# A change to a kernel

A Trainium2 kernel in raw Bass. Each change is traced through the code before it is run; then its result is given, and at the end why.

## The inputs

From the reference program:

~~~python
kernel_name = 'mk_flamingo_gated_d2_seqx_r4_f535c4'
~~~

The reference program's inputs, by name, type and shape:

~~~text
x: float32 [8, 512, 256]
ctx_1024: float32 [8, 1601, 256]
mask_BxSxS2_ff0: float32 [8, 512, 1601]
mask_1x1xSxS2_if1: int32 [1, 1, 512, 1601]
g_xattn: float32 [2]
g_ffn: float32 [2]
L0_xattn_W_q: float32 [256, 256]
L0_xattn_W_k: float32 [256, 256]
L0_xattn_W_v: float32 [256, 256]
L0_ffn_Wq: float32 [256, 1024]
L0_ffn_bq: float32 [1024]
L0_ffn_Wk: float32 [256, 1024]
L0_ffn_bk: float32 [1024]
L0_ffn_Wv: float32 [256, 1024]
L0_ffn_bv: float32 [1024]
L0_ffn_Wr: float32 [256, 16]
L0_ffn_br: float32 [16]
L0_ffn_Wo: float32 [256, 256]
L0_ffn_bo: float32 [256]
L1_xattn_w_q: float32 [256, 256]
L1_xattn_b_q: float32 [256]
L1_xattn_w_k: float32 [256, 256]
L1_xattn_b_k: float32 [256]
L1_xattn_w_v: float32 [256, 256]
L1_xattn_b_v: float32 [256]
L1_xattn_w_o: float32 [256, 256]
L1_xattn_b_o: float32 [256]
L1_ffn_w_gate: float32 [256, 8]
L1_ffn_b_gate: float32 [8]
L1_ffn_W1: float32 [8, 256, 1024]
L1_ffn_b1: float32 [8, 1024]
L1_ffn_W2: float32 [8, 1024, 256]
L1_ffn_b2: float32 [8, 256]
~~~

## The kernel

This version passes the check below. Parts that the changes do not touch are left out, as marked.

~~~python
from collections import namedtuple
from contextlib import ExitStack
import numpy as np
import concourse.bass as bass
from concourse import mybir
from concourse.bass import IndirectOffsetOnAxis
F32 = mybir.dt.float32
BF16 = mybir.dt.bfloat16
I32 = mybir.dt.int32
U32 = mybir.dt.uint32
ALU = mybir.AluOpType
ACT = mybir.ActivationFunctionType
AX = mybir.AxisListType
B, S, C, D = 8, 512, 1601, 256
P = 128
QT = S // P
KD = D // P
CT = -(-C // P)
# ... lines 19 to 26 left out
HC, DC = 16, 16
GH = 4
NG = HC // GH
# ... lines 30 to 36 left out
UN = CT * GH
NU = NG * UN
RING = 8
NE, FF = 8, 1024
FM = FF // P
TOK = B * S
NT = TOK // P
# ... lines 44 to 47 left out
TE = NT - QT
# ... lines 49 to 52 left out
MB, F0, F1, F2, SB, VB = (0, 1), 2, 3, 4, (5, 6), 7
MB_END = MB + (F0, F1)
MT = (47, 46, 47, 47)
# ... lines 56 to 64 left out
U_SB = [79 + 5 * k + 3 * (k >= 4) for k in range(8)]
U_TB = [U_SB[i // 2] + 6 + 2 * (i % 2) for i in range(16)]
U_PVB, U_OB, U_LC = (U_SB[3] + 11, U_SB[7] + 11), (132, 133), 135
U_QG, U_XC, U_QC = (136, 138), (143, 146), (150, 152)
U_S = [141, 144, 147, 149] + [154 + 12 * t + d for t in range(3) for d in (0, 3, 6, 8)]
U_T = [U_S[4 * t + 3] + 4 + 2 * j for t in range(QT) for j in range(4)]
U_PV = [199 + 13 * c // 10 for c in range(2 * CT)]
N_LO = 6
Plan = namedtuple("Plan", "SC OA LB XB RL K V QB KB VB LA XA SB TB PVB OB LC QG XC QC S T PV wrap ctx")
LOOP = Plan(SC=12, OA=U_OA, LB=U_LB, XB=U_XB, RL=U_RL, K=U_K, V=U_V, QB=U_QB, KB=U_KB, VB=U_VB, LA=U_LA, XA=U_XA,
            SB=U_SB, TB=U_TB, PVB=U_PVB, OB=U_OB, LC=U_LC, QG=U_QG, XC=U_XC, QC=U_QC, S=U_S, T=U_T, PV=U_PV,
            wrap=NU, ctx=170)
O_SB = [111 + 3 * k + 3 * (k >= 4) for k in range(8)]
FIRST = Plan(SC=49, OA=(75, 77), LB=79, XB=(86, 88), RL=92, K=[78, 80, 94, 96, 98, 99, 100, 101],
             V=[79, 81, 82, 90, 93, 95, 97], QB=(104, 105), KB=(106, 107), VB=(108, 109), LA=0, XA=(7, 9),
             SB=O_SB, TB=[O_SB[i // 2] + 6 + 2 * (i % 2) for i in range(16)], PVB=(O_SB[3] + 11, O_SB[7] + 11),
             OB=(150, 151), LC=153, QG=(10, 12), XC=(161, 163), QC=(165, 167),
             S=[14, 15, 16, 17, 18, 19, 20, 21, 26, 27, 28, 29, 34, 35, 36, 37],
             T=[22, 23, 24, 25, 30, 31, 32, 33, 38, 39, 40, 41, 43, 44, 45, 46],
             PV=[48 + c for c in range(2 * CT)], wrap=0, ctx=0)
SECOND = FIRST._replace(LA=100, XA=(112, 115), QG=(153, 155),
                        S=[168, 170, 172, 174] + [178 + 10 * t + d for t in range(3) for d in (0, 2, 4, 6)],
                        T=[178 + 10 * t + 2 * j for t in range(QT) for j in range(4)],
                        PV=[216 + c for c in range(sum(u < NU for u in U_PV))], ctx=180)
W_PIECE, W_ROWS = (186, 218), 222
W_END = 226
class Ticks:
    def __init__(self, sem):
        self.sem, self.base, self.n = sem, 0, 0
    def tick(self):
        self.n += 1
        return self.sem, 1
    def now(self):
        return self.base + self.n
# ... lines 99 to 139 left out
def norm_d(n):
    return 4 * n + 7 if n < B - 2 else 3 * B + n
# ... lines 142 to 144 left out
def flamingo(nc, a):
    ctx_stack = ExitStack()
    with ctx_stack:
        def sem(name):
            return ctx_stack.enter_context(nc.semaphore(name))
        def sb(name, shape, dt):
            return ctx_stack.enter_context(nc.sbuf_tensor(name, shape, dt))
        PS = ctx_stack.enter_context(nc.psum_tensor("PS", [P, 8, 512], F32))
        ident = sb("ident", [P, P], F32)
        identb = sb("identb", [P, P], BF16)
# ... lines 155 to 162 left out
        woC = sb("woC", [P, KD, D], F32)
        bqC = sb("bqC", [P, KD], F32)
        bkC = sb("bkC", [P, KD], F32)
        bvC = sb("bvC", [P, D], F32)
        boB = sb("boB", [P, D], F32)
        boC = sb("boC", [P, D], F32)
        wgD = sb("wgD", [P, KD, NE], F32)
        bgD = sb("bgD", [P, NE], F32)
        tg = sb("tg", [P, 4], F32)
        mhalf = sb("mhalf", [P, QT], F32)
        mflag = sb("mflag", [P, 2], I32)
        expert = sb("expert", [P, NT], F32)
# ... lines 175 to 194 left out
        lg = sb("lg", [P, QT, NE], F32)
        lgd = sb("lgd", [P, QT, NE], F32)
        mx8 = sb("mx8", [P, QT, 8], F32)
        ix8 = sb("ix8", [P, QT, 8], U32)
# ... lines 199 to 247 left out
        xc = take([QT, D], F32)
        xn = take([QT, D], F32)
        xT = take([KD, S], F32)
# ... lines 251 to 254 left out
        ao = take([QT, D], F32)
        aoT = xT
# ... lines 257 to 310 left out
        ld = {n: sem("ld_" + n) for n in ("a", "w", "x", "ctxN", "ctxT", "mk0", "mk1", "mk2", "mk3", "k", "ws", "mT",
                                     "ones")}
        kd_stored = [sem(f"kd_stored{i}") for i in range(2)]
        qd_stored = [sem(f"qd_stored{i}") for i in range(KD)]
        ks_lo = [sem(f"ks_lo{i}") for i in range(2)]
        ks_hi = [sem(f"ks_hi{i}") for i in range(2)]
        qs_loaded = [sem(f"qs_loaded{i}") for i in range(3)]
        m_loaded = sem("m_loaded")
        v_stored = [sem(f"v_stored{i}") for i in range(2)]
        vc_lo, vc_hi = sem("vc_lo"), sem("vc_hi")
        x_stored, n_stored, w_stored = sem("x_stored"), sem("n_stored"), sem("w_stored")
        v_var, g_rstd, v_xn, pe_xT, a_xT = (sem(n) for n in ("v_var", "g_rstd", "v_xn", "pe_xT", "a_xT"))
        pe_qg, a_qg, pe_sA, v_ttr, v_nmA, a_expA, pe_ptA, a_ptA, pe_otA, a_otA, v_rcA, pe_oA, v_oA = (
            sem(n) for n in ("pe_qg", "a_qg", "pe_sA", "v_ttr", "v_nmA", "a_expA", "pe_ptA", "a_ptA", "pe_otA",
                             "a_otA", "v_rcA", "pe_oA", "v_oA"))
        v_ms, pe_rl, v_rm, a_re, v_idx, pe_kp, a_kh, v_kr, g_ks, g_xb = (
            sem(n) for n in ("v_ms", "pe_rl", "v_rm", "a_re", "v_idx", "pe_kp", "a_kh", "v_kr", "g_ks", "g_xb"))
        pe_qB, v_qB, pe_kB, a_kB, pe_vB, a_vB, pe_sB, v_nmB, a_expB, v_pB, pe_tB, a_ptB, pe_pvB, v_otB, pe_oB, v_oB = (
            sem(n) for n in ("pe_qB", "v_qB", "pe_kB", "a_kB", "pe_vB", "a_vB", "pe_sB", "v_nmB", "a_expB", "v_pB",
                             "pe_tB", "a_ptB", "pe_pvB", "v_otB", "pe_oB", "v_oB"))
# ... lines 331 to 338 stand in the diff
            sem(n) for n in ("g_set", "v_set", "pe_set", "a_set", "v_mT", "v_mf"))
        g_late, v_oh, pe_rank, v_tex, v_ohr, v_oht, pe_id, v_id = (
            sem(n) for n in ("g_late", "v_oh", "pe_rank", "v_tex", "v_ohr", "v_oht", "pe_id", "v_id"))
        w1_loaded, w2_loaded = ([sem(f"w{k}_loaded{i}") for i in range(WB)] for k in (1, 2))
        xs_loaded = [sem(f"xs_loaded{i}") for i in range(XB)]
        pe_xsT, v_xsT, pe_h, a_h, pe_y, v_y = (sem(n) for n in ("pe_xsT", "v_xsT", "pe_h", "a_h", "pe_y", "v_y"))
        ys_stored = [sem(f"ys_stored{i}") for i in range(2)]
        v_wt, v_raw, pe_head = sem("v_wt"), sem("v_raw"), sem("pe_head")
        NK, NW = 3, 14
        block = ctx_stack.enter_context(nc.Block())
        @block.sync
        def _(sp):
            k2 = "(k p) n -> p k n"
            sp.dma_start(qgA, a["A_WqWk"].rearrange(k2, p=P)).then_inc(ld["a"], 16)
            for dst, src in (
                    (wkC[:], a["C_WkT"].rearrange(k2, p=P)), (wvC[:], a["C_WvT"].rearrange(k2, p=P)),
                    (bkC[:], a["C_bk"])):
                sp.dma_start(dst, src).then_inc(ld["k"], 16)
            sp.wait_ge(ld["mk1"], 16)
            for dst, src in (
# ... lines 359 to 367 left out
                sp.dma_start(dst, src).then_inc(ld["w"], 16)
            def gather_heads(n):
                sp.wait_ge(v_idx, n + 1)
                sp.nop(nofuse=True)
                _, heads = nc.values_load_multi_w_load_instructions(
# ... lines 373 to 416 left out
            def attend(b, u):
                n = b + 1
                g, v = u // UN, u % UN
                if v == 0:
                    past(sp, pe_st, NU * b + u)
                    if g < NG - 1 and b >= 0:
                        load_k(b, g + 1, 1)
                    elif g == NG - 1 and n < B:
                        load_k(n, 0, 1)
                    if g < 2 and b >= 0:
                        load_q(b, g + 2)
                    elif g == NG - 1 and n < B:
                        load_q(n, 1)
                if u == 3 and b >= 0:
                    past(sp, pe_pv, UN * b)
                    load_v(b, N_LO, CT, vc_hi)
                if v == 30:
                    if g < NG - 2 and b >= 0:
                        sp.wait_ge(pe_st, NU * b + u - 2)
                        load_k(b, g + 2, 0)
                    elif g >= NG - 2 and n < B:
                        past(sp, pe_st, NU * b + u - 2)
                        load_k(n, g + 2 - NG, 0)
                if u == 184 and n < B:
                    past(sp, pe_pv, UN * b + 3 * CT + N_LO)
                    load_v(n, 0, N_LO, vc_lo)
                if v == MT[g] + 1:
                    if g < NG - 1 and b >= 0:
                        copy_m(b, g + 1)
                    elif g == NG - 1 and n < B:
                        copy_m(n, 0)
# ... lines 448 to 527 left out
        def _(pool):
            pool.memset(ident[:], 0.0).then_inc(g_set, 1)
            pool.memset(identb[:], 0.0).then_inc(g_set, 1)
            pool.memset(mhalf[:], -0.5).then_inc(g_set, 1)
            def load_x(n):
                pool.dma_start(xin, a["x"][bass.ds(n, 1)].rearrange("o (t p) n -> p (o t) n", p=P)
                               ).then_inc(ld["x"], 16)
            def load_ctx(n):
                src = a["ctx"][bass.ds(n, 1)].rearrange("o c n -> (o c) n")
                pool.dma_start(ctxN[:, 0:CT - 1, :], src[0:(CT - 1) * P, :].rearrange("(c p) n -> p c n", p=P)
                               ).then_inc(ld["ctxN"], 16)
                pool.dma_start(ctxN[0:CL, CT - 1, :], src[(CT - 1) * P:C, :]).then_inc(ld["ctxN"], 16)
            def load_ctxT(n):
                pool.dma_start(ctxT, a["ctxT"][bass.ds(n, 1)].rearrange("o (k p) c -> p (o k) c", p=P)
                               ).then_inc(ld["ctxT"], 16)
            def load_mask(n, t):
                src = a["A_mask"][bass.ds(n, 1)].rearrange("o q c -> (o q) c")
                pool.dma_start(wA(n, t), src[t * P:(t + 1) * P, :]).then_inc(ld[f"mk{t if n == 0 else t % 2}"], 16)
# ... lines 546 to 550 left out
            for m in (ident, identb):
# ... lines 552 to 558 left out
            def split_k(n, u):
                w = M_CH[u % NCH][1]
                pool.wait_ge(v_kr, 8 * n + u + 1)
                pool.nop(nofuse=True)
                pool.tensor_copy(kp[u % 2][:, 1, 0:w], kr[u % 2][:, 0:w]).then_inc(g_self, 1)
                pool.wait_ge(g_self, 8 * n + u + 1)
                pool.tensor_tensor(kp[u % 2][:, 2, 0:w], kr[u % 2][:, 0:w], kp[u % 2][:, 1, 0:w],
# ... lines 566 to 574 stand in the diff
                pool.wait_ge(v_oB, QT * (b + 1))
                if b:
                    pool.wait_ge(x_stored, 16 * b)
                    pool.wait_ge(v_xn, 4 * norm_d(b - 1) + 4)
                pool.tensor_tensor(xc, xw, boC[:].unsqueeze(1).broadcast_to([P, QT, D]), ALU.add).then_inc(g_xc, 1)
            def prepare(n, u, p):
                if u == p.LB + 3:
                    root(norm_b(n))
                if u == p.XB[0] + 1:
                    pool.wait_ge(v_xn, 4 * norm_b(n) + 4)
                    pool.tensor_tensor(xw, xw, boB[:].unsqueeze(1).broadcast_to([P, QT, D]), ALU.add).then_inc(g_xb, 1)
# ... lines 586 to 681 left out
        def _(act):
# ... lines 683 to 692 left out
            def evac_pa(n, i):
                t, j = i // 4, i % 4
                bank = turn_a_bank(n, i)
# ... lines 696 to 724 left out
            def evac_v(n, i):
                act.wait_ge(pe_vp, VP * n + i + 1)
                past(act, v_stored[i % 2], 16 * ((4, 3)[i % 2] * n + i // 2))
                bank = v_bank(n, i)
# ... lines 729 to 794 left out
            def copy_rows(bb, g):
                act.wait_ge(pe_mT, NG * bb + g + 1)
                act.activation(mrow[:], PS[0:3 * GH, MB[0], 0:S // 2].bitcast(BF16), ACT.Copy).then_inc(a_mrow, 1)
            def evac_o(bb, g):
                act.wait_ge(pe_pv, UN * bb + CT * (g + 1))
                act.activation(oc, PS[:, VB, :], ACT.Copy).then_inc(a_oc, 1)
            def attend(b, u):
                n = b + 1
                g, v = u // UN, u % UN
                if v == MT[g]:
                    if g < NG - 1:
                        copy_rows(b, g + 1)
                    elif n < B:
                        copy_rows(n, 0)
                r = rows(v // GH)
                act.wait_ge(pe_st, NU * b + u + 1)
                past(act, pe_pv, UN * b + (u - RING) // GH + 1)
                act.activation(pr[u % RING][0:r, :], PS[0:r, s_bank(v), :], ACT.Exp).then_inc(a_expC, 1)
                if v == 2 and g:
                    evac_o(b, g - 1)
            for w in range(W_END):
# ... lines 816 to 829 stand in the diff
                        give_out(b, u)
                    if b + 1 < B:
# ... lines 832 to 837 stand in the diff
                for m in range(FM):
                    bank, at = h_place(j, m)
                    act.wait_ge(pe_h, HBK * j + m // (FM // HBK) + 1)
                    act.activation(hT[:, m, :], PS[:, bank, at:at + TS], ACT.Relu,
                                   bias=b1[par][:, m:m + 1]).then_inc(a_h, 1)
            for j in range(ET):
                hidden(j)
        @block.tensor
        def _(pe):
            mm, tr = nc.tensor.matmul, nc.tensor.transpose
            FB = (F0, F1)
            def nothing():
                pass
            pe.wait_ge(ld["a"], 16)
            for m in range(KD):
                for k in range(KD):
                    last = mm(PS[:, m, 0:D], qgA[:, k, m * P:(m + 1) * P], qgA[:, k, D:2 * D],
                              start=k == 0, stop=k == KD - 1)
# ... lines 856 to 861 stand in the diff
                for t in range(QT):
                    last = tr(PS[:, F2, t * P:(t + 1) * P], xn[:, t, k * P:(k + 1) * P], ident[:])
                last.then_inc(pe_xT, 1)
            def project_qg(n, LA, m, piece):
                pe.wait_ge(a_xT, 2 * LA + 2)
                past(pe, v_oB, QT * (n - 1) + 2 * m + 2 if n else 0)
                for k in range(KD):
                    last = mm(PS[:, FB[m], :], gA[:, k, m * P:(m + 1) * P], xT[:, k, :],
# ... lines 870 to 873 left out
            def score_a(n, i, piece):
                t, (c0, w) = i // 4, A_CH[i % 4]
                if i < 2:
                    pe.wait_ge(a_qg, 2 * n + 2)
                    pe.wait_ge(ld["ctxT"], 16 * (n + 1))
# ... lines 879 to 1032 left out
            def project_q(n, LC, m, piece):
                pe.wait_ge(a_xT, 2 * LC + 2)
                if n == 0:
                    pe.wait_ge(a_qg, 4)
                elif n + 1 < B:
                    pe.wait_ge(v_ttr, 16 * n + m + 19)
                else:
                    pe.wait_ge(v_oB, QT * n + 2 * m + 2)
                for k in range(KD):
                    last = mm(PS[:, FB[m], :], wqC[:, k, m * P:(m + 1) * P], xT[:, k, :],
                              start=k == 0, stop=k == KD - 1)
                    if k == 0:
                        piece()
# ... lines 1046 to 1052 stand in the diff
                        pe.wait_ge(a_xT, 2 * norm_c(B - 1) + 2)
                    else:
                        pe.wait_ge(v_lg, B - 1)
                else:
                    pe.wait_ge(a_aT, 2 * e + 1)
                for t in range(QT):
                    last = tr(PS[:, F2, t * P:(t + 1) * P], ao[:, t, k * P:(k + 1) * P], ident[:])
                last.then_inc(pe_aT, 1)
            def out_c(e, j, piece):
                if j == 0:
                    pe.wait_ge(a_aT, 2 * e + 2)
                else:
                    pe.wait_ge(v_oC, QT * e + 2)
                for t in (2 * j, 2 * j + 1):
                    for k in range(KD):
                        last = mm(PS[:, F2, t % 2 * D:(t % 2 + 1) * D], aoT[:, k, t * P:(t + 1) * P], woC[:, k, :],
# ... lines 1069 to 1071 left out
                last.then_inc(pe_oC, 1)
            def gate(LD, piece):
                pe.wait_ge(a_xT, 2 * LD + 2)
# ... lines 1075 to 1080 left out
                last.then_inc(pe_gate, 1)
            def project_v(n, i, piece):
                if n == 0:
                    pe.wait_ge(ld["k"], 16 * NK)
# ... lines 1085 to 1184 left out
            def scores_c(bb, g, i, with_mask):
# ... lines 1186 to 1195 left out
                bank = ring[i % len(ring)]
# ... lines 1197 to 1211 left out
            def scores_t(b, g, v, with_mask):
# ... lines 1213 to 1218 left out
                bank = s_bank(v)
# ... lines 1220 to 1224 left out
            def values_c(bb, g, c):
                if c == 0:
                    past(pe, v_ao, NG * bb + g)
                if g == 0 and c == 0:
                    pe.wait_ge(vc_lo, 16 * (bb + 1))
                if g == 0 and c == N_LO:
                    pe.wait_ge(vc_hi, 16 * (bb + 1))
                pe.wait_ge(a_expC, NU * bb + UN * g + GH * (c + 1))
                r = rows(c)
                for h in range(GH):
                    last = mm(PS[32 * h:32 * h + DC + 1, VB, :], vc[0:r, c, g * GH + h, :],
                              pr[(UN * g + GH * c + h) % RING][0:r, :], start=c == 0, stop=c == CT - 1)
                last.then_inc(pe_pv, 1)
            def transpose_o(bb, g):
                pe.wait_ge(a_oc, NG * bb + g + 1)
                for t in range(QT):
                    last = tr(PS[:, VB, t * P:(t + 1) * P], oc[:, t * P:(t + 1) * P], ident[:])
                last.then_inc(pe_oT, 1)
# ... lines 1243 to 1247 left out
            def step(b, u, with_mask):
                g, v = u // UN, u % UN
                nb, ng, ahead = ahead_of(b, u)
                if v == MT[g] and 0 <= nb < B:
                    transpose_m(nb, ng)
                if 0 <= b < B:
                    scores_t(b, g, v, with_mask)
                todo = iter(ahead)
                def piece():
                    for i in todo:
                        scores_c(nb, ng, i, with_mask)
                        break
                piece()
                if 0 <= b < B:
                    if v == 2 and g:
                        values_c(b, g - 1, CT - 1)
                    if v == 4 and g:
                        transpose_o(b, g - 1)
                    if v >= 7 and v % GH == GH - 1:
                        values_c(b, g, v // GH - 1)
                        piece()
                if b >= 1 and u == 2:
                    values_c(b - 1, NG - 1, CT - 1)
                if b >= 1 and u == 4:
                    transpose_o(b - 1, NG - 1)
                if b >= 1:
                    give_out(b, u, piece)
                if 0 <= b + 1 < B:
                    prepare(b + 1, u, LOOP, piece)
                if b + 2 < B:
                    start_next(b + 2, u, LOOP, piece)
                if b == B - 1 and u == 163:
                    pe.wait_ge(v_oh, 1)
                    ohf = oh[:, 0:TE, :].rearrange("p t e -> p (t e)")
                    mm(PS[:, F2, 0:TE * NE], lt, ohf, start=True, stop=True).then_inc(pe_rank, 1)
# ... lines 1283 to 1289 stand in the diff
                if W_PIECE[0] <= w < W_PIECE[1]:
                    for i in (2 * (w - W_PIECE[0]), 2 * (w - W_PIECE[0]) + 1):
                        scores_c(0, 0, i, with_mask)
                if w == W_ROWS:
                    transpose_m(0, 0)
            def attend(with_mask):
                for w in range(W_PIECE[0], W_END):
                    open_step(w, with_mask)
                for b in range(B):
                    for u in range(NU):
                        step(b, u, with_mask)
            for w in range(W_PIECE[0]):
                open_step(w)
            pe.wait_ge(v_mf, 1)
            masked = pe.value_load(mflag[0:1, 0:1], min_val=0, max_val=1)
            pe.wait_ge(ld["ones"], 32)
            with pe.If(masked != 0):
# ... lines 1307 to 1314 stand in the diff
                    last = mm(PS[:, 0, t * NE:(t + 1) * NE], lt if i == t else onesD, oh[:, TE + i, :],
                              start=i == 0, stop=i == t)
# ... lines 1317 to 1323 stand in the diff
                    pe.wait_ge(v_oht, 5)
                for k in range(2):
                    last = mm(PS[:, 1, 0:NJ], ohr[k][:, i, :], oht[:, i, :], start=i == 0 and k == 0,
                              stop=i == NT - 1 and k == 1)
            last.then_inc(pe_id, 1)
            pe.wait_ge(v_raw, 1)
            mm(PS[:, 2, 0:NJ], row0, raw, start=True, stop=True).then_inc(pe_head, 1)
            def turn_rows(j):
# ... lines 1332 to 1334 left out
                for kk in range(KD):
                    for t in range(NH):
                        last = tr(PS[:, j % 2, kk * TS + t * P:kk * TS + (t + 1) * P],
                                  xs[j % XB][:, t, kk * P:(kk + 1) * P], ident[:])
                last.then_inc(pe_xsT, 1)
            def hidden(j):
                pe.wait_ge(w1_loaded[j % WB], 32 * (j // WB + 1))
                pe.wait_ge(v_xsT, j + 1)
                for m in range(FM):
                    bank, at = h_place(j, m)
                    for kk in range(KD):
                        last = mm(PS[:, bank, at:at + TS], w1[j % WB][:, kk, m * P:(m + 1) * P], xsT[j % 2][:, kk, :],
# ... lines 1347 to 1349 left out
            def outputs(j):
                pe.wait_ge(w2_loaded[j % WB], 32 * (j // WB + 1))
                for t in range(NH):
                    past(pe, v_y, NH * j + t - 1)
                    for m in range(FM):
                        if t == 0:
                            pe.wait_ge(a_h, FM * j + m + 1)
# ... lines 1357 to 1362 stand in the diff
                if j + 1 < ET:
                    turn_rows(j + 1)
                outputs(j)
        @block.vector
        def _(dve):
            own = Ticks(v_self)
            v = nc.vector
            v.memset(PS[:, VB, :], 0.0).then_inc(v_set, 1)
            v.memset(small[:], 0.0).then_inc(v_set, 1)
            def set_mask():
                dve.wait_ge(ld["mT"], 32)
                v.tensor_scalar(maskT[:, 0:CT - 1, :], mraw[:, 0:CT - 1, :], 0.0, MASKED,
                                ALU.is_equal, ALU.mult).then_inc(*own.tick())
                v.tensor_scalar(maskT[0:CL, CT - 1, :], mraw[0:CL, CT - 1, :], 0.0, MASKED,
                                ALU.is_equal, ALU.mult).then_inc(*own.tick())
                dve.wait_ge(v_self, own.now())
                v.tensor_reduce(small[:, 20:21], maskT[:, 0:CT - 1, :], AX.XY, ALU.min,
                                negate=True).then_inc(*own.tick())
                v.tensor_reduce(small[0:CL, 21:22], maskT[0:CL, CT - 1, :], AX.X, ALU.min,
                                negate=True).then_inc(*own.tick())
                dve.wait_ge(v_self, own.now())
                v.tensor_tensor(small[:, 20:21], small[:, 20:21], small[:, 21:22], ALU.max).then_inc(v_mT, 2)
            def set_flag():
# ... lines 1386 to 1392 stand in the diff
                for t in ts:
                    v.bn_stats(st[:, t, :], src[:, t, :]).then_inc(*own.tick())
            def ln_aggr():
                dve.wait_ge(v_self, own.now())
                dve.nop(nofuse=True)
                for t in range(QT):
                    v.bn_aggr(mv[:, t, :], st[:, t, :]).then_inc(*own.tick())
                dve.wait_ge(v_self, own.now())
                v.tensor_scalar(vpe[:], mv[:, :, 1], EPS, None, ALU.add).then_inc(v_var, 1)
            def ln_norm(L, src, ts):
                dve.wait_ge(g_rstd, L + 1)
                for t in ts:
                    v.tensor_scalar(xn[:, t, :], src[:, t, :], mv[:, t, 0:1], rstd[:, t:t + 1],
                                    ALU.subtract, ALU.mult).then_inc(v_xn, 1)
            def add_mask(n, i):
                t, (c0, w) = i // 4, A_CH[i % 4]
                if i % 4 == 0 and n == 0:
                    dve.wait_ge(ld[f"mk{t}"], 16)
                elif i % 4 == 0:
                    dve.wait_ge(ld[f"mk{t % 2}"], 16 * (2 * n + t // 2))
# ... lines 1413 to 1423 left out
            def scale_a(n):
# ... lines 1425 to 1427 left out
                v.tensor_scalar(rcA, rcA, tg[:, 0:1], None, ALU.mult).then_inc(v_rcA, 1)
# ... lines 1429 to 1457 left out
            def route_3(n):
                dve.wait_ge(v_self, own.now())
                v.tensor_scalar(rt[0:1, 6, 0:ACTIVE], rti[0:1, 0, 0:ACTIVE], -1.0, float(HB),
                                ALU.mult, ALU.add).then_inc(*own.tick())
                dve.wait_ge(v_self, own.now())
                dve.nop(nofuse=True)
                v.max(rt[0:1, 7, 0:8], rt[0:1, 6, 0:8]).then_inc(*own.tick())
                dve.wait_ge(v_self, own.now())
                v.tensor_scalar(rti[0:1, 1, :], rt[0:1, 7, 0:8], -1.0, float(HB),
                                ALU.mult, ALU.add).then_inc(v_idx, 1)
# ... lines 1468 to 1478 left out
            def normalise(n, i):
                dve.wait_ge(a_expB, 16 * n + i + 1)
                v.reciprocal(rsB[:, i:i + 1], rsB[:, i:i + 1]).then_inc(*own.tick())
                dve.wait_ge(v_self, own.now())
                v.tensor_scalar(pB[i % 4], pB[i % 4], rsB[:, i:i + 1], None, ALU.mult).then_inc(v_pB, 1)
            def residual_b(n, j):
# ... lines 1485 to 1487 left out
                for t in (2 * j, 2 * j + 1):
                    v.scalar_tensor_tensor(out=xw[:, t, :], in0=PS[:, (F0, F1)[j], t % 2 * D:(t % 2 + 1) * D],
                                           scalar=tg[:, 2:3], in1=xw[:, t, :], op0=ALU.mult,
                                           op1=ALU.add).then_inc(v_oB, 1)
            def residual_c(e, j):
                if j == 0:
                    dve.wait_ge(g_xc, e + 1)
                dve.wait_ge(pe_oC, 2 * e + j + 1)
                for t in (2 * j, 2 * j + 1):
                    v.scalar_tensor_tensor(out=xc[:, t, :], in0=PS[:, F2, t % 2 * D:(t % 2 + 1) * D],
# ... lines 1498 to 1517 stand in the diff
                dve.wait_ge(v_self, own.now())
                v.reciprocal(rw[:], ssum[:]).then_inc(*own.tick())
                dve.wait_ge(v_self, own.now())
                past(dve, w_stored, 16 * e)
                v.tensor_scalar(w16[:], rw[:].unsqueeze(2).broadcast_to([P, QT, 16]), tg[:, 3:4], None,
                                ALU.mult).then_inc(v_wt, 1)
            def give_out(b, u, piece):
# ... lines 1525 to 1530 left out
                if w == 0:
                    dve.wait_ge(v_oC, QT * (e + 1))
                if w in (0, 1):
                    ln_stats(xc, (2 * w, 2 * w + 1))
# ... lines 1535 to 1627 left out
            def start_next(m, u, p, piece):
                w = u - p.LA
                if w == 0:
                    dve.wait_ge(ld["x"], 16 * (m + 1))
# ... lines 1632 to 1644 left out
            def maxima(bb, g, i):
                h, t, j = chunk(i)
                dve.wait_ge(pe_sC, NG * NSC * bb + NSC * g + i + 1)
                v.tensor_reduce(mxC[:, h, t, j:j + 1], PS[:, m_ring(bb, g)[i % len(m_ring(bb, g))], 0:M_CH[j][1]], AX.X,
                                ALU.max).then_inc(v_mx, 1)
            def split_m(bb, g):
                dve.wait_ge(v_mx, NG * NSC * bb + NSC * (g + 1))
                v.tensor_reduce(nmC[:].rearrange("p t h -> p h t"), mxC[:], AX.X, ALU.max,
                                negate=True).then_inc(*own.tick())
                dve.wait_ge(v_self, own.now())
                past(dve, pe_mT, NG * bb + g)
                v.tensor_copy(npt[:, :, 0, :], nmC[:]).then_inc(*own.tick())
                dve.wait_ge(v_self, own.now())
                v.tensor_tensor(nmr[:], nmC[:], npt[:, :, 0, :], ALU.subtract).then_inc(*own.tick())
                dve.wait_ge(v_self, own.now())
                v.tensor_copy(npt[:, :, 1, :], nmr[:]).then_inc(*own.tick())
                dve.wait_ge(v_self, own.now())
                v.tensor_tensor(npt[:, :, 2, :], nmr[:], npt[:, :, 1, :], ALU.subtract).then_inc(v_np, 1)
            def heads_out(bb, g):
                dve.wait_ge(pe_oT, NG * bb + g + 1)
                src = PS[:, VB, :].rearrange("p (t h d) -> p t h d", t=QT, h=GH)
                v.reciprocal(rcC[:], src[:, :, :, DC]).then_inc(*own.tick())
                dve.wait_ge(v_self, own.now())
                for t in range(QT):
# ... lines 1669 to 1675 stand in the diff
                    return (b, g + 1, chunks(g, v)) if 0 <= b < B else (b, g + 1, ())
                return (b + 1, 0, chunks(g, v)) if 0 <= b + 1 < B else (b + 1, 0, ())
            def alone(ins):
                ins.then_inc(*own.tick())
                dve.wait_ge(v_self, own.now())
            def mark(t0, t1):
                n = t1 - t0
                v.tensor_tensor(oh[:, t0:t1, :], expert[:, t0:t1].unsqueeze(2).broadcast_to([P, n, NE]),
                                iota_e.unsqueeze(1).broadcast_to([P, n, NE]), ALU.is_equal).then_inc(v_oh, 1)
            def split_rank(t0, t1, rank):
                n = t1 - t0
                alone(v.tensor_tensor(pick[:, t0:t1, :], rank, oh[:, t0:t1, :], ALU.mult))
                alone(v.tensor_reduce(rk[:, t0:t1], pick[:, t0:t1, :], AX.X, ALU.add))
                alone(v.tensor_tensor(over[:, 0:n, :], rk[:, t0:t1].unsqueeze(2).broadcast_to([P, n, NT - 1]),
                                      iota_q.unsqueeze(1).broadcast_to([P, n, NT - 1]), ALU.is_ge))
                alone(v.tensor_reduce(rq[:, t0:t1], over[:, 0:n, :], AX.X, ALU.add))
# ... lines 1692 to 1694 left out
                for i in range(t0, t1):
                    v.tensor_scalar(ohr[0][:, i, :], iota_r, rr[:, i:i + 1], float(P * i - TOK),
                                    ALU.is_equal, ALU.mult).then_inc(v_ohr, 1)
                    v.tensor_scalar(ohr[1][:, i, :], iota_r, rr[:, i:i + 1], pmr[:, i:i + 1],
                                    ALU.is_equal, ALU.mult).then_inc(v_ohr, 1)
            def mark_early():
                dve.wait_ge(g_late, 15)
                dve.wait_ge(v_self, own.now())
                mark(0, TE)
            def rank_early():
# ... lines 1705 to 1707 left out
                while step_ < TE:
                    dst = inc[n_pass % 2]
                    v.tensor_copy(dst[:, 0:step_, :], src[:, 0:step_, :]).then_inc(*own.tick())
                    alone(v.tensor_tensor(dst[:, step_:, :], src[:, step_:, :], src[:, :TE - step_, :], ALU.add))
                    src, step_, n_pass = dst, 2 * step_, n_pass + 1
                v.tensor_copy(base, src[:, TE - 1, :]).then_inc(*own.tick())
                alone(v.tensor_tensor(tot, src, tot, ALU.subtract))
                alone(v.tensor_tensor(tot, tot, PS[:, F2, 0:TE * NE].rearrange("p (t e) -> p t e", t=TE), ALU.add))
                split_rank(0, TE, tot)
            dve.wait_ge(pe_set, KD)
            v.tensor_scalar(gA[:], PS[:, 0:KD, 0:D], 1.0 / 16.0, None, ALU.mult).then_inc(v_set, 1)
            def nothing():
                pass
            for w in range(W_END):
# ... lines 1722 to 1726 left out
                        maxima(0, 0, i)
                if w == W_PIECE[1]:
                    split_m(0, 0)
                if w == 40:
                    set_mask()
                if w == 44:
# ... lines 1733 to 1743 stand in the diff
                    todo = iter(ahead)
                    def piece():
                        for i in todo:
                            maxima(nb, ng, i)
                            break
                    piece()
                    if b >= 1:
                        give_out(b, u, piece)
                    if b + 1 < B:
                        prepare(b + 1, u, LOOP, piece)
                    if b + 2 < B:
# ... lines 1755 to 1767 stand in the diff
            alone(v.tensor_tensor(cmp, ncount.unsqueeze(2).broadcast_to([P, NE, TOK // TS]),
                                  iota_k.unsqueeze(1).broadcast_to([P, NE, TOK // TS]), ALU.is_gt))
            alone(v.tensor_reduce(tiles, cmp, AX.X, ALU.add))
            alone(v.tensor_tensor(cmpb, tiles.unsqueeze(1).broadcast_to([P, NE, NE]), below, ALU.mult))
            alone(v.tensor_reduce(tbase, cmpb, AX.X, ALU.add))
            alone(v.tensor_tensor(tend, tbase, tiles, ALU.add))
            alone(v.tensor_tensor(tcmp, tend.unsqueeze(1).broadcast_to([P, ET, NE]),
                                  iota_t.unsqueeze(2).broadcast_to([P, ET, NE]), ALU.is_le))
            alone(v.tensor_reduce(texf, tcmp, AX.X, ALU.add))
            alone(v.scalar_tensor_tensor(out=used, in0=tiles, scalar=0.0, in1=iota_e, op0=ALU.is_gt, op1=ALU.mult))
            alone(v.tensor_reduce(top, used, AX.X, ALU.max))
            v.tensor_scalar(tex, texf, top, None, ALU.min).then_inc(v_tex, 1)
            v.tensor_scalar(tbase, tbase, float(NH), None, ALU.mult).then_inc(*own.tick())
            def columns(t0, t1, pieces):
# ... lines 1782 to 1787 left out
                for i in range(t0, t1, k):
                    v.tensor_tensor(oht[:, i:i + k, :], tj[:, i:i + k].unsqueeze(2).broadcast_to([P, k, NJ]),
                                    iota_j.unsqueeze(1).broadcast_to([P, k, NJ]), ALU.is_equal).then_inc(v_oht, 1)
            dve.wait_ge(v_self, own.now())
            columns(0, TE, 4)
            v.tensor_scalar(empty, iota_j, tend[:, NE - 1:NE], None, ALU.is_ge).then_inc(*own.tick())
            v.tensor_scalar(final, iota_j, tend[:, NE - 1:NE], -1.0, ALU.subtract, ALU.is_equal).then_inc(*own.tick())
# ... lines 1795 to 1802 left out
            v.tensor_scalar(here, PS[:, 1, 0:NJ], spare, None, ALU.add).then_inc(*own.tick())
            dve.wait_ge(pe_head, 1)
            v.tensor_scalar(head, PS[:, 2, 0:NJ], lane, None, ALU.subtract).then_inc(*own.tick())
# ... lines 1806 to 1878 left out
~~~

## The check

Each version is built for the chip and then run in the instruction-level simulator with its race detector on. The run must end, and the outputs must be finite and agree with the reference within bounds. A version can fail by a data race, a semaphore race, a deadlock, NaN or inf, wrong values, a read of memory that it has not written, or a refusal by the build. The simulator fills memory that was never written with NaN and refuses most reads of bytes that still belong to an earlier tile.

## Change 1, to the kernel above

~~~diff
--- before.py
+++ after.py
@@ -331,8 +331,9 @@
         pe_qC, v_tq, a_qh, v_qs, pe_vp, a_vp, pe_sC, v_mx, v_np, pe_mT, a_mrow, pe_st, a_expC, pe_pv, a_oc, pe_oT = (
             sem(n) for n in ("pe_qC", "v_tq", "a_qh", "v_qs", "pe_vp", "a_vp", "pe_sC", "v_mx", "v_np", "pe_mT",
                              "a_mrow", "pe_st", "a_expC", "pe_pv", "a_oc", "pe_oT"))
-        v_ao, g_ab, g_xc, pe_aT, a_aT, pe_oC, v_oC, pe_gate, v_lg, v_gd, a_ge = (
-            sem(n) for n in ("v_ao", "g_ab", "g_xc", "pe_aT", "a_aT", "pe_oC", "v_oC", "pe_gate", "v_lg", "v_gd",
+        pe_bv, a_bv = sem("pe_bv"), sem("a_bv")
+        v_ao, v_half, g_xc, pe_aT, a_aT, pe_oC, v_oC, pe_gate, v_lg, v_gd, a_ge = (
+            sem(n) for n in ("v_ao", "v_half", "g_xc", "pe_aT", "a_aT", "pe_oC", "v_oC", "pe_gate", "v_lg", "v_gd",
                              "a_ge"))
         v_self, g_self = sem("v_self"), sem("g_self")
         g_set, v_set, pe_set, a_set, v_mT, v_mf = (
@@ -566,9 +567,6 @@
                                    ALU.subtract).then_inc(g_ks, 1)
             def give_out(b, u):
                 e = b - 1
-                if u == 5:
-                    pool.wait_ge(v_ao, NG * (e + 1))
-                    pool.tensor_tensor(ao, ao, bvC[:].unsqueeze(1).broadcast_to([P, QT, D]), ALU.add).then_inc(g_ab, 1)
                 if u == U_LD + 3:
                     root(norm_d(e))
             def keep_residual(b):
@@ -816,14 +814,16 @@
                 prepare(0, w, FIRST)
                 start_next(0, w, FIRST)
                 start_next(1, w, SECOND)
+                if w == 41:
+                    act.wait_ge(pe_bv, 1)
+                    act.activation(ao[:, 0, :], PS[:, VB, 0:D], ACT.Copy).then_inc(a_bv, 1)
                 if w == 42:
                     set_gains()
                 if w == W_ROWS + 2:
                     copy_rows(0, 0)
-            for b in range(B + 1):
+            for b in range(B):
                 for u in range(NU):
-                    if b < B:
-                        attend(b, u)
+                    attend(b, u)
                     if b >= 1 and u == 2:
                         evac_o(b - 1, NG - 1)
                     if b >= 1:
@@ -832,6 +832,18 @@
                         prepare(b + 1, u, LOOP)
                     if b + 2 < B:
                         start_next(b + 2, u, LOOP)
+            e, LD = B - 1, norm_d(B - 1)
+            evac_o(e, NG - 1)
+            for j in range(2):
+                act.wait_ge(pe_aT, 2 * e + j + 1)
+                act.activation(aoT[:, :, 2 * j * P:2 * (j + 1) * P],
+                               PS[:, (F2, F0)[j], :].rearrange("p (k q) -> p k q", k=KD), ACT.Copy).then_inc(a_aT, 1)
+            for j in range(2):
+                act.wait_ge(pe_xT, 2 * LD + j + 1)
+                act.activation(xT[:, :, 2 * j * P:2 * (j + 1) * P],
+                               PS[:, (F2, F0)[j], :].rearrange("p (k q) -> p k q", k=KD), ACT.Copy).then_inc(a_xT, 1)
+            act.wait_ge(v_gd, B)
+            act.activation(lgd[:], lgd[:], ACT.Exp).then_inc(a_ge, 1)
             def hidden(j):
                 par = j % WB
                 act.wait_ge(w1_loaded[par], 32 * (j // WB + 1))
@@ -856,6 +868,10 @@
                 last.then_inc(pe_set, 1)
             pe.wait_ge(g_set, 6)
             pe.wait_ge(v_set, 3)
+            def warm(n):
+                for _ in range(n):
+                    mm(PS[:, SB[0], :].rearrange("p (t q) -> p t q", t=QT), identb[:],
+                       identb[:].unsqueeze(1).broadcast_to([P, QT, P]), start=True, stop=True)
             def turn_x(L, k):
                 pe.wait_ge(v_xn, 4 * L + 4)
                 past(pe, a_xT, 2 * L + k)
@@ -1046,7 +1062,7 @@
                 last.then_inc(pe_qC, 1)
             def turn_o(e, k):
                 if k == 0:
-                    pe.wait_ge(g_ab, e + 1)
+                    pe.wait_ge(v_ao, NG * (e + 1))
                     if e < B - 2:
                         pe.wait_ge(a_ptA, 16 * (e + 3))
                     elif e == B - 2:
@@ -1283,7 +1299,23 @@
                     mm(PS[:, F2, TE * NE:2 * TE * NE], onesD, ohf, start=True, stop=True).then_inc(pe_rank, 1)
                 for i in todo:
                     scores_c(nb, ng, i, with_mask)
+            def fold_bias(k):
+                if k == 0:
+                    pe.wait_ge(ld["w"], 16 * NW)
+                    pe.wait_ge(v_set, 3)
+                    for k in range(KD):
+                        last = tr(PS[:, VB, k * P:(k + 1) * P], bvC[:, k * P:(k + 1) * P], ident[:])
+                    last.then_inc(pe_bv, 1)
+                else:
+                    pe.wait_ge(a_bv, 1)
+                    for k in range(KD):
+                        last = mm(PS[:, VB, D:2 * D], ao[:, 0, k * P:(k + 1) * P], woC[:, k, :],
+                                  start=k == 0, stop=k == KD - 1)
+                    last.then_inc(pe_bv, 1)
             def open_step(w, with_mask=False):
+                for k in range(2):
+                    if w == 40 + 2 * k:
+                        fold_bias(k)
                 prepare(0, w, FIRST)
                 start_next(0, w, FIRST)
                 start_next(1, w, SECOND)
@@ -1307,8 +1339,43 @@
                 attend(True)
             with pe.Else():
                 attend(False)
-            for u in range(NU):
-                step(B, u, False)
+            e, LD = B - 1, norm_d(B - 1)
+            values_c(e, NG - 1, CT - 1)
+            transpose_o(e, NG - 1)
+            for j in range(2):
+                if j == 0:
+                    pe.wait_ge(v_half, 1)
+                    pe.wait_ge(v_lg, B - 1)
+                else:
+                    pe.wait_ge(v_ao, NG * B)
+                for k in range(KD):
+                    for i in range(2):
+                        last = tr(PS[:, (F2, F0)[j], (2 * k + i) * P:(2 * k + i + 1) * P],
+                                  ao[:, 2 * j + i, k * P:(k + 1) * P], ident[:])
+                last.then_inc(pe_aT, 1)
+            for j in range(2):
+                pe.wait_ge(a_aT, 2 * e + j + 1)
+                for i in range(2):
+                    for k in range(KD):
+                        last = mm(PS[:, (F1, MB[0])[j], i * D:(i + 1) * D], aoT[:, k, (2 * j + i) * P:(2 * j + i + 1) * P],
+                                  woC[:, k, :], start=k == 0, stop=k == KD - 1)
+                last.then_inc(pe_oC, 1)
+            warm(15)
+            for j in range(2):
+                pe.wait_ge(v_xn, 4 * LD + 2 * j + 2)
+                for k in range(KD):
+                    for i in range(2):
+                        last = tr(PS[:, (F2, F0)[j], (2 * k + i) * P:(2 * k + i + 1) * P],
+                                  xn[:, 2 * j + i, k * P:(k + 1) * P], ident[:])
+                last.then_inc(pe_xT, 1)
+            for j in range(2):
+                pe.wait_ge(a_xT, 2 * LD + j + 1)
+                for t in (2 * j, 2 * j + 1):
+                    for k in range(KD):
+                        last = mm(PS[:, F1, t * NE:(t + 1) * NE], xT[:, k, t * P:(t + 1) * P], wgD[:, k, :],
+                                  start=k == 0, stop=k == KD - 1)
+            last.then_inc(pe_gate, 1)
+            warm(6)
             for t in range(QT):
                 pe.wait_ge(v_oh, 2)
                 for i in range(t + 1):
@@ -1317,7 +1384,10 @@
             for i in range(QT):
                 last = mm(PS[:, 0, QT * NE:(QT + 1) * NE], onesD, oh[:, TE + i, :], start=i == 0, stop=i == QT - 1)
             last.then_inc(pe_rank, 1)
+            warm(16)
             for i in range(NT):
+                if i == TE:
+                    warm(12)
                 if i % 7 == 0 and i < TE:
                     pe.wait_ge(v_oht, i // 7 + 1)
                 if i == TE:
@@ -1357,6 +1427,7 @@
                         last = mm(PS[:, 6 + (NH * j + t) % 2, 0:D], hT[:, m, t * P:(t + 1) * P], w2[j % WB][:, m, :],
                                   start=m == 0, stop=m == FM - 1)
                     last.then_inc(pe_y, 1)
+            warm(28)
             turn_rows(0)
             for j in range(ET):
                 hidden(j)
@@ -1386,7 +1457,10 @@
                 dve.wait_ge(g_set, 7)
                 v.tensor_scalar(mflag[:, 0:1], small[:, 32:33], 0.0, None, ALU.is_gt).then_inc(v_mf, 1)
             def set_gains():
+                dve.wait_ge(pe_bv, 2)
+                v.tensor_tensor(boC[:], boC[:], PS[:, VB, D:2 * D], ALU.add).then_inc(*own.tick())
                 dve.wait_ge(a_set, 1)
+                dve.wait_ge(v_self, own.now())
                 v.tensor_scalar(boB[:], boB[:], tg[:, 2:3], None, ALU.mult).then_inc(v_set, 1)
                 v.tensor_scalar(boC[:], boC[:], tg[:, 1:2], None, ALU.mult).then_inc(v_set, 1)
             def ln_stats(src, ts):
@@ -1498,20 +1572,21 @@
                                            scalar=tg[:, 1:2], in1=xc[:, t, :], op0=ALU.mult,
                                            op1=ALU.add).then_inc(v_oC, 1)
             def gate_1(e):
+                bank = F1 if e == B - 1 else F2
                 dve.wait_ge(pe_gate, e + 1)
-                v.tensor_tensor(lg[:], PS[:, F2, 0:QT * NE].rearrange("p (t e) -> p t e", t=QT),
+                v.tensor_tensor(lg[:], PS[:, bank, 0:QT * NE].rearrange("p (t e) -> p t e", t=QT),
                                 bgD[:].unsqueeze(1).broadcast_to([P, QT, NE]), ALU.add).then_inc(v_lg, 1)
                 dve.wait_ge(v_lg, e + 1)
                 dve.nop(nofuse=True)
                 for t in range(QT):
                     v.max(mx8[:, t, :], lg[:, t, :]).then_inc(*own.tick())
                 dve.wait_ge(v_self, own.now())
+                for t in range(QT):
+                    v.max_index(ix8[:, t, :], mx8[:, t, :], lg[:, t, :]).then_inc(*own.tick())
+                dve.wait_ge(v_self, own.now())
+                v.tensor_copy(expert[:, bass.ds(QT * e, QT)], ix8[:, :, 0]).then_inc(*own.tick())
                 v.tensor_tensor(lgd[:], lg[:], mx8[:, :, 0:1].broadcast_to([P, QT, NE]),
                                 ALU.subtract).then_inc(v_gd, 1)
-                for t in range(QT):
-                    v.max_index(ix8[:, t, :], mx8[:, t, :], lg[:, t, :]).then_inc(*own.tick())
-                dve.wait_ge(v_self, own.now())
-                v.tensor_copy(expert[:, bass.ds(QT * e, QT)], ix8[:, :, 0]).then_inc(*own.tick())
             def gate_2(e):
                 dve.wait_ge(a_ge, e + 1)
                 v.tensor_reduce(ssum[:], lgd[:], AX.X, ALU.add).then_inc(*own.tick())
@@ -1669,7 +1744,12 @@
                     ins = v.tensor_tensor(
                         ao[:, t, g * GH * DC:(g + 1) * GH * DC].rearrange("p (h d) -> p h d", h=GH),
                         src[:, t, :, 0:DC], rcC[:, t, :].unsqueeze(2).broadcast_to([P, GH, DC]), ALU.mult)
-                    ins.then_inc(*own.tick()) if t < QT - 1 else ins.then_inc(v_ao, 1)
+                    if t == QT - 1:
+                        ins.then_inc(v_ao, 1)
+                    elif t == 1 and bb == B - 1 and g == NG - 1:
+                        ins.then_inc(v_half, 1)
+                    else:
+                        ins.then_inc(*own.tick())
             def ahead_of(b, u):
                 g, v = u // UN, u % UN
                 if g < NG - 1:
@@ -1733,11 +1813,11 @@
                     set_gains()
                 if w == 136:
                     set_flag()
-            for b in range(B + 1):
+            for b in range(B):
                 for u in range(NU):
                     g, w = u // UN, u % UN
                     nb, ng, ahead = ahead_of(b, u)
-                    if w == 5 and g and b < B:
+                    if w == 5 and g:
                         heads_out(b, g - 1)
                     if u == 5 and b >= 1:
                         heads_out(b - 1, NG - 1)
@@ -1755,13 +1835,30 @@
                         start_next(b + 2, u, LOOP, piece)
                     for i in todo:
                         maxima(nb, ng, i)
-                    if w == MT[g] - 2 and nb < B and (b < B):
+                    if w == MT[g] - 2 and nb < B:
                         split_m(nb, ng)
                     if b == B - 1 and u == 160:
                         mark_early()
                     if b == B - 1 and u == 166:
                         rank_early()
+            e = B - 1
+            heads_out(e, NG - 1)
+            for j in range(2):
+                if j == 0:
+                    dve.wait_ge(g_xc, B)
+                dve.wait_ge(pe_oC, 2 * e + j + 1)
+                for t in (2 * j, 2 * j + 1):
+                    v.scalar_tensor_tensor(out=xc[:, t, :], in0=PS[:, (F1, MB[0])[j], t % 2 * D:(t % 2 + 1) * D],
+                                           scalar=tg[:, 1:2], in1=xc[:, t, :], op0=ALU.mult,
+                                           op1=ALU.add).then_inc(v_oC, 1)
+                dve.wait_ge(v_oC, QT * e + 2 * j + 2)
+                ln_stats(xc, (2 * j, 2 * j + 1))
+            ln_aggr()
+            dve.wait_ge(n_stored, 16 * e)
+            ln_norm(norm_d(e), xc, range(QT))
+            gate_1(e)
             mark(TE, NT)
+            gate_2(e)
             dve.wait_ge(pe_rank, 3)
             dve.wait_ge(v_ohr, 2 * TE)
             alone(v.tensor_tensor(ncount, base, PS[:, 0, QT * NE:(QT + 1) * NE], ALU.add))
~~~

### Trace

1. The hunks, in order.
 - Semaphores: `pe_bv`, `a_bv` and `v_half` are new, `g_ab` is gone. The tuple keeps 11 names against 11.
 - Pool `give_out`: the addition of `bvC` to `ao` goes.
 - ACT: at w 41 it copies PS bank VB (7) to `ao[:, 0, :]`. Its loop shrinks to B, and a tail is added with `aoT`, `xT` and `lgd`.
 - PE: `warm` writes bank 5. `turn_o` waits on `v_ao`. `fold_bias` runs at w 40 and 42 in bank 7. The step loop for b = B becomes a tail using banks 4, 2, 3 and 0. Warm calls of 15, 6, 16, 12 and 28 are added.
 - DVE: `set_gains` folds the bias into `boC`. `gate_1` picks its bank and reorders the `expert` copy. `heads_out` increments `v_half`. The loop shrinks to B, and a tail runs residual, norm, `gate_1`, `mark`, `gate_2`.

2. Algebra of the fold. (o + bv)Wo + bo equals oWo + (bo + bv·Wo). `bvC` holds bv on every partition, so its two transposes put bv chunks down the partitions, all 128 columns equal. `ao[:, 0, k*P:(k+1)*P]` as stationary operand against `woC[:, k, :]` gives bv·Wo in every row. `set_gains` adds that to `boC` before multiplying by `tg[:, 1:2]`, matching `residual_c`, which scales the projection by the same gain. The values agree.

3. Does the fold order its accesses? PE at w 40 increments `pe_bv` to 1. ACT at 41 waits for 1, copies, and increments `a_bv`. PE at 42 waits for that and brings `pe_bv` to 2. DVE at 44 waits for 2. Each wait looks back to an earlier step, so these lines make no cycle. `boC` is written with `own.tick()` and `dve.wait_ge(v_self, own.now())` precedes the scaling. DVE has one PSUM input, which is legal. The two halves of bank 7 are used in turn: the second is written only after ACT read the first.

4. Next user of bank 7 in the printed code: `values_c(0, 0, 0)`. Is it after the DVE read? DVE waits for that read in `set_gains`, then runs `set_flag` at 136; PE waits `v_mf` before attending. Closed. The memset zeros in rows 17 to 31 of each quadrant are now finite bias data. After transposition those are columns d > DC, and `heads_out` reads only 0:DC and DC. Whether `turn_a_bank` or the arena place of `ao` meets w 40 to 44 lies in left-out lines; nothing is concluded from it.

5. `g_ab` removal. `turn_o` now waits `v_ao >= NG*(e+1)`, the last write of `ao` by `heads_out`. All four t instructions are on DVE, which the Trainium skill's PSUM page calls strict FIFO; the increment sits on the last one, as it did when Pool waited on `v_ao`. No printed line waits on `g_ab` any longer.

6. Tail attention. `values_c(7, 3, 12)` waits `a_expC >= 8*NU`, so every exp read of banks 5 and 6 is done before `warm(15)` writes bank 5. `warm` has a [128,128] bf16 stationary operand and 4x128 = 512 moving columns, one bank of fp32. `evac_o(7, 3)` waits `pe_pv` 52*7 + 13*4 = 416, the full count. `transpose_o` waits `a_oc` 32. DVE `heads_out` waits `pe_oT` 32, then increments `v_half` at t = 1 and `v_ao` to 32 at t = 3.

7. Tail banks. j = 0 transposes into F2 after `v_half` and `v_lg >= 7`. `gate_1(6)` and `rank_early` precede `heads_out(7, 3)` on DVE, and `rank_early` closes its reads with `alone`. All earlier ACT reads precede `a_oc` 32. j = 1 goes to F0 after `v_ao`. Outputs go to F1 and MB[0], both free by the same two chains. Transposes at (2k+i)*P match ACT's `"p (k q) -> p k q"` with q = 256 and the destination `2*j*P:2*(j+1)*P`.

8. Counts. `pe_aT` and `a_aT` reach 15 and 16 for e = 7; `pe_oC` 15 and 16; `v_oC` 30 and 32. LD = norm_d(7) = 24 + 7 = 31, so `v_xn` is 126 and 128, `pe_xT` and `a_xT` 63 and 64, `g_rstd` 32. Pool keeps `root(norm_d(e))`; its loop is left out and not altered by the diff. `xT` aliases `aoT`: ACT overwrites it after `pe_xT` 63, which PE issues after the output matmuls, and matmuls complete in order. Counts close.

9. Gate bank. PE writes F1 after `a_xT` 63, which follows `v_xn` 126, after DVE's residual read of F1. `gate_1(7)` picks `F1`. ACT waits `v_gd` 8 and exponentiates `lgd`; `gate_2` waits `a_ge` 8. No cycle: PE's later `v_oh >= 2` comes from `mark`, which now precedes `gate_2`.

10. The reordered end of `gate_1` and its neighbour. The new last two instructions are `v.tensor_copy(expert[:, bass.ds(QT * e, QT)], ix8[:, :, 0]).then_inc(*own.tick())`, then the `lgd` subtraction incrementing `v_gd`. For e = 7 the copy writes columns 28 to 31. The tail next runs `mark(TE, NT)`, TE = 32 - 4 = 28, whose instruction reads `expert[:, t0:t1]`, exactly columns 28 to 31. Is there a wait between? The last `dve.wait_ge(v_self, own.now())` in `gate_1` stands before the copy and covers only `max_index`. `mark` is printed whole and contains no wait. The subtraction waits on nothing, and DVE never waits on `v_gd`.

11. Was it waited for before? In the old order `gate_2` ran inside the loop before `mark`, and its `dve.wait_ge(v_self, own.now())` covered the tick of the copy. Moving `mark` ahead of `gate_2` takes that wait away from this read. The early path keeps its own: `mark_early` has `dve.wait_ge(v_self, own.now())` ahead of `mark(0, TE)`.

12. Does issue order suffice? The Trainium skill's VectorE page says the drain does not make a same-engine read-after-write safe, and treats such a dependency as needing a semaphore. It adds that one intervening DVE op removed the stale read in its measurement, and the `lgd` subtraction does intervene. So the data may well be right, but no semaphore orders the two accesses, and that is what a race detector examines. The surrounding code waits on every comparable dependency, including the new `boC` pair.

13. Remaining places. `mark` brings `v_oh` to 2, and PE then writes bank 0, whose residual reader on DVE finished before `v_xn`. `pe_rank` reaches 3. `warm(28)` stays on bank 5, written only by PE. These close.

14. Weighing. Values, counts and banks of the tail hold up in the printed lines. The one open dependency is the write of `expert[:, 28:32]` followed by its read in `mark(TE, NT)` with no wait on the copy's tick, present on every schedule. The forecast is a data race reported at that read; the chance left for a pass is that the detector accepts in-order DVE execution across the intervening subtraction.

Verdict before the run: it fails with a data race (chance of passing: 22 in 100).

### Result

The version failed with a data race.

~~~text
RaceCondition: Single-core race (core 0)
READ(expert) without proper synchronization with prior op WRITE(expert) which is DVE instruction #4021, but this READ is only synchronized with DVE instructions through #4020.
Prior Instruction I-57737 : DVE TensorCopy wait:S[v_self]>=853 out=[dt.float32@expert_set+28:[[32, 128], [1, 4]]] in=[dt.uint32@ix8_set:[[32, 128], [8, 4]]]  update:S[v_self]++1
Current Instruction I-57739 : DVE TensorTensor out=[dt.bfloat16@reg_set+9664:[[95200, 128], [1, 32]]] in=[dt.float32@expert_set+28:[[32, 128], [1, 4], [0, 8]], dt.float32@reg_set+8157:[[47600, 128], [0, 4], [1, 8]]] op=AluOpType.is_equal  update:S[v_oh]++1
~~~

## Why change 1 failed

Another version passed the same check. Against the failing version:

~~~diff
--- before.py
+++ after.py
@@ -1857,6 +1857,7 @@
             dve.wait_ge(n_stored, 16 * e)
             ln_norm(norm_d(e), xc, range(QT))
             gate_1(e)
+            dve.wait_ge(v_self, own.now())
             mark(TE, NT)
             gate_2(e)
             dve.wait_ge(pe_rank, 3)
~~~

The message names the pair. `gate_1(e)` now ends with `v.tensor_copy(expert[:, bass.ds(QT * e, QT)], ix8[:, :, 0])` (I-57737, DVE #4021), then the `lgd` subtraction, which waits on nothing. The tail next runs `mark(TE, NT)`. With e = 7 the copy writes columns 28 to 31; TE = 32 - 4 = 28, so `mark` reads the same four (I-57739). The copy itself waits for `v_self` 853 and ticks it afterwards. No wait between the copy and the read covers that tick, so the read is synchronized only through #4020.

The order of `gate_2` decides it. Its `dve.wait_ge(v_self, own.now())` after the `ssum` reduction covers the copy, but change 1 calls it after `mark`. Likely it stood before `mark` in the passing kernel, through the left-out part of `give_out`.

The repair's `dve.wait_ge(v_self, own.now())` between `gate_1(e)` and `mark(TE, NT)` waits for the copy's tick. It cures the ordering.

The rule comes from the message: a DVE read needs a wait or an explicit drain covering the earlier DVE write of the same bytes. The VectorE page agrees that the DRAIN does not make such a read safe, yet reports that one intervening DVE op removed the stale reads it measured. The subtraction is such an op, so harm on a chip is unclear (not run).

The trace in hindsight. The forecast was right. Steps 10 to 12 decided it: columns 28 to 31, no wait before `mark`, and `gate_2` moved behind it; the message names the same pair.

Step 10 says the last wait "covers only `max_index`". `own.now()` is `self.base + self.n`, so it covers every earlier own tick, the `v.max` ones included; the finding stands.

Step 11 on `gate_2` running "inside the loop" rests on left-out lines of `give_out`. Step 12's "every comparable dependency" and step 13's "written only by PE" rest on other left-out lines too.

The repaired version passed, which settles, for the simulator, the bank and arena doubt left in step 4. The race reported in the failing run settles the detector doubt in step 14.

To carry over. When a block of Vector instructions is moved behind a consumer, check which wait inside it covered the producer's last tick, since Vector issue order alone did not satisfy the race detector here, even with an instruction in between.
